# A change to a kernel

A Trainium2 kernel in Tile. Each change is traced through the code before it is run; then its result is given, and at the end why.

## The inputs

The reference program's inputs, by name, type and shape:

~~~text
x: float32 [16, 256, 256]
ctx_1024: float32 [16, 120, 256]
g_xattn: float32 [1]
g_ffn: float32 [1]
L0_xattn_pe: float32 [512, 64]
L0_xattn_W_in: float32 [256, 256]
L0_xattn_b_in: float32 [256]
L0_xattn_g_ln: float32 [256]
L0_xattn_beta_ln: float32 [256]
L0_xattn_Wp1: float32 [64, 320]
L0_xattn_bp1: float32 [320]
L0_xattn_Wp2: float32 [320, 256]
L0_xattn_bp2: float32 [256]
L0_xattn_a: float32 [1]
L0_xattn_g1: float32 [256]
L0_xattn_be1: float32 [256]
L0_xattn_W1a: float32 [256, 512]
L0_xattn_b1a: float32 [512]
L0_xattn_W1b: float32 [512, 256]
L0_xattn_b1b: float32 [256]
L0_xattn_g2: float32 [256]
L0_xattn_be2: float32 [256]
L0_xattn_W2a: float32 [256, 512]
L0_xattn_b2a: float32 [512]
L0_xattn_W2b: float32 [512, 256]
L0_xattn_b2b: float32 [256]
L0_ffn_Wm: float32 [256, 256]
L0_ffn_bm: float32 [256]
L0_ffn_expert_emb: float32 [32, 16]
L0_ffn_W1: float32 [16, 32, 128]
L0_ffn_b1: float32 [16, 128]
L0_ffn_W2: float32 [16, 128, 32]
L0_ffn_b2: float32 [16, 32]
L0_ffn_Wo: float32 [256, 256]
L0_ffn_bo: float32 [256]
~~~

## The kernel

This version passes the check below.

~~~python
from contextlib import ExitStack
from functools import partial
from itertools import chain
import concourse.bass as bass
import concourse.tile as tile
from concourse import mybir
from concourse.masks import make_identity
from concourse._compat import with_exitstack
FP = mybir.dt.float32
FR = mybir.dt.float32r
I32 = mybir.dt.int32
AF = mybir.ActivationFunctionType
ALU = mybir.AluOpType
AX = mybir.AxisListType
PSUM = bass.MemoryType.PSUM
DRAM = bass.MemoryType.DRAM
P = 128
B, L, D = 16, 256, 256
S = 120
SH = S // 2
LF = 512
DPOS = 64
DP1 = DPOS + D
DFF = 2 * D
NM = DFF // P
H, HD, E, I = 8, 32, 16, 128
NT = B * L // P
NB = 8
TB = 512
EPS = 1e-5
PW = 320
CH = 8
NK = D // CH
KST = 3 * HD + 2
GE = 2
AHEAD = 3
LOG2E = 1.4426950408889634
MAGIC = 1.5 * 2**23 + 127
EXP2 = (-0.00132646, 0.00967162, -0.05550735, 0.2402224, -0.69314698)
NH = 4
N1 = 4
BY_SCALAR = 8, 0, 0
FINISH = 8 * 3 * D
ROUTE = 8 * P + 12 * TB + 7 * TB + 4 * P
MLP = 8 * P + 24 * TB + 12 * NM * D
IDLE = 2 * TB
PARTS = 1, 1, 1
HALVES = ("turn", "first", "turn", "first"), ("conv", "second", "conv", "second")
SHARES = ("gpsimd", 0, 3), ("vector", 3, 2), ("vector", 5, 3)
AT = 5, 7, 9
SPARSE = 2
LAG = 2
LOAD = E + 2
LASTS = 20, 20
SWITCH = 20, 16
COLS, at = {}, 0
for name, n in (
    ("bp1", 3), ("bp2", 2), ("g1", 2), ("be1", 2), ("b1a", 4), ("g2", 2), ("be2", 2), ("b2a", 4),
    ("bm", 2), ("b2", 16), ("a", 1), ("g_xattn", 1), ("g_ffn", 1),
):
    COLS[name] = at
    at += n
NCOL = at
ROWS_Z = {n: i * D for i, n in enumerate(("b_in", "g_ln", "beta_ln"))}
ROWS = {n: i * D for i, n in enumerate(("b1b", "b2b", "bo"))}
NROW = 3 * D
@with_exitstack
def block_kernel(
    ctx: ExitStack, tc, x, ctx_t, pe_t, cols, rows_z, rows, W_in, Wp1, Wp2, W1a, W1b, W2a, W2b,
    Wm, emb, W1, b1, W2, Wo, out,
):
    nc = tc.nc
    dram = ctx.enter_context(tc.tile_pool(name="dram", bufs=1, space=DRAM))
    base = ctx.enter_context(tc.tile_pool(name="base", bufs=1))
    const = ctx.enter_context(tc.tile_pool(name="const", bufs=1))
    small = ctx.enter_context(tc.tile_pool(name="small", bufs=2))
    x_tiles = x.rearrange("(t p) d -> p t d", p=P)
    out_tiles = out.rearrange("(t p) d -> p t d", p=P)
    cv = const.tile([P, NCOL], FP, name="cv")
    ident = const.tile([P, P], FP, name="ident")
    rev = const.tile([P, E], FP, name="rev")
    Y = const.tile([P, NT, D], FP, name="Y")
    mv1 = const.tile([P, NT, 2], FP, name="mv1")
    mv2 = const.tile([P, NT, 2], FP, name="mv2")
    mv3 = const.tile([P, NT, 2], FP, name="mv3")
    def col(name, i=0, n=P):
        c = COLS[name] + i
        return cv[0:n, c : c + 1]
    def scalar(name, func):
        t = const.tile([P, 1], FP, name=f"s_{name}")
        nc.scalar.activation(t, col(name), func)
        return t
    def split(hi, lo, src, scale, eng=None):
        eng = eng or nc.vector
        eng.tensor_scalar(hi, src, scale, None, ALU.mult)
        nc.vector.scalar_tensor_tensor(lo, src, scale, hi.bitcast(FP), ALU.mult, ALU.subtract)
    def rsqrt_eps(name, v, n, parts=P, twice=False, pool=small):
        m = 2 * n if twice else n
        ve, r, t = (
            pool.tile([P, m], FP, name=f"{name}_{k}", tag=f"{name}_{k}", bufs=2)[0:parts]
            for k in ("ve", "r", "t")
        )
        nc.vector.tensor_scalar(ve[:, 0:n], v, EPS, None, ALU.add)
        if twice:
            nc.vector.tensor_scalar(ve[:, n:], v, 1 + EPS, EPS * EPS, ALU.mult, ALU.add)
        nc.vector.tensor_scalar(
            t.bitcast(I32), ve.bitcast(I32), 1, None, ALU.arith_shift_right
        )
        nc.vector.tensor_scalar(
            r.bitcast(I32), t.bitcast(I32), -1.0, float(0x5F3759DF), ALU.mult, ALU.add
        )
        for _ in range(3):
            nc.vector.scalar_tensor_tensor(t, r, -0.5, r, ALU.mult, ALU.mult)
            nc.vector.tensor_tensor(t, t, ve, ALU.mult)
            nc.vector.scalar_tensor_tensor(r, t, 1.5, r, ALU.add, ALU.mult)
        return r
    def stats(mv, i, src, parts=P):
        st = small.tile([P, 6], FP, name="bn", tag="bn", bufs=4)[0:parts]
        nc.vector.bn_stats(st, src)
        nc.vector.bn_aggr(mv[0:parts, i, :], st)
    def normed(dst, src, mv, t0, r, by_scalar):
        mean = mv[:, t0 : t0 + 4, 0]
        if by_scalar:
            off = small.tile([P, 4], FP, name="off", tag="off", bufs=4)
            nc.vector.scalar_tensor_tensor(off, mean, -1.0, r, ALU.mult, ALU.mult)
        for j in range(4):
            c = slice(j, j + 1)
            if by_scalar:
                nc.scalar.activation(
                    dst[:, j, :], src[:, j, :], AF.Identity, bias=off[:, c], scale=r[:, c]
                )
            else:
                nc.vector.tensor_scalar(
                    dst[:, j, :], src[:, j, :], mean[:, c], r[:, c], ALU.subtract, ALU.mult
                )
    def parted(dst, src, row, n):
        for j in range(0, 4, 4 // n):
            k = slice(j, j + 4 // n)
            nc.gpsimd.tensor_tensor(
                dst[:, k, :], src[:, k, :], row.unsqueeze(1).to_broadcast([P, 4 // n, D]), ALU.add
            )
    def three(out, pairs):
        n = len(pairs)
        for i, ((l_hi, l_lo), (r_hi, r_lo)) in enumerate(pairs):
            for j, (l, r) in enumerate(((l_hi, r_hi), (l_hi, r_lo), (l_lo, r_hi))):
                nc.tensor.matmul(
                    out=out, lhsT=l, rhs=r, start=(i == 0 and j == 0),
                    stop=(i == n - 1 and j == 2),
                )
    def shift_through(ps, w, be, b, dst):
        for m in range(NM):
            for k in range(2):
                nc.tensor.matmul(
                    out=ps[:, m : m + 1], lhsT=w[:, k, bass.ts(m, P)], rhs=col(be, k),
                    start=(k == 0), stop=(k == 1),
                )
            yield
        c = COLS[b]
        nc.vector.tensor_tensor(dst, ps[:, 0:NM], cv[:, c : c + NM], ALU.add)
    def pair(pool, name, shape, bufs=1):
        return tuple(
            pool.tile(shape, FR, name=f"{name}_{k}", tag=f"{name}_{k}", bufs=bufs)
            for k in ("hi", "lo")
        )
    places = [None]
    def turn(job, bank):
        places.append(places.pop(0))
        job.nt = places[0] or pair(base, "nt", [P, 2, TB])
        for k in range(2):
            ps = bank("turn")
            for j in range(4):
                nc.tensor.transpose(ps[:, bass.ts(j, P)], job.n[:, j, bass.ts(k, P)], ident)
            hi, lo = (t[:, k] for t in job.nt)
            nc.scalar.copy(hi, ps)
            nc.vector.tensor_tensor(lo, ps, hi.bitcast(FP), ALU.subtract)
            yield 4 * P
    def project(ps, job, w, m):
        hi, lo = job.nt
        c = bass.ts(m, P)
        three(ps, [((w[0][:, k, c], w[1][:, k, c]), (hi[:, k], lo[:, k])) for k in range(2)])
    behind = {}
    def first(job, bank, w, b, bh, by_table):
        job.s = []
        for m in range(NM):
            ps = bank("first")
            project(ps, job, w, m)
            hi, lo = pair(s_in[0], "s", [P, TB], s_in[1])
            job.s.append((hi, lo))
            f = base.tile([P, TB], FP, name="silu", tag="silu", bufs=2)
            if by_table:
                nc.scalar.activation(hi, ps, AF.Silu, bias=b[:, m : m + 1])
                behind["act"] = nc.scalar.activation(f, ps, AF.Silu, bias=b[:, m : m + 1])
            else:
                nc.scalar.activation(f, ps, AF.Tanh, bias=bh[:, m : m + 1], scale=0.5)
                nc.vector.tensor_scalar(f, f, 0.5, 0.5, ALU.mult, ALU.add)
                nc.vector.scalar_tensor_tensor(f, ps, b[:, m : m + 1], f, ALU.add, ALU.mult)
                nc.vector.tensor_copy(hi, f)
            eng = nc.vector if by_table and m >= NM // 2 else nc.gpsimd
            ins = eng.tensor_tensor(lo, f, hi.bitcast(FP), ALU.subtract)
            if eng is nc.gpsimd:
                behind["pool"] = ins
            yield 6 * TB
    def second(job, bank, v, done, wide):
        s = job.s
        def part(ps, j2, j, k, halves, whole):
            c = bass.ts(2 * j2 + j, P)
            for i, (l, r) in halves:
                nc.tensor.matmul(
                    out=ps[:, j, :], lhsT=s[k][l][:, c], rhs=v[r][:, k],
                    start=(k == 0 and i == 0 and not (whole and j)),
                    stop=(k == NM - 1 and i == 2 and not (whole and not j)),
                )
        halves = tuple(enumerate(((0, 0), (0, 1), (1, 0))))
        def two():
            return bank("second").rearrange("p (j d) -> p j d", j=2)
        if wide:
            both = [two(), two()]
            for k in range(NM):
                for h in (halves[:2], halves[2:]):
                    for j in range(4):
                        part(both[j // 2], j // 2, j % 2, k, h, True)
                if k < NM - 1:
                    yield
            for j2 in range(2):
                done(j2, both[j2])
            yield
            return
        for j2 in range(2):
            ps = two()
            for j in range(2):
                for k in range(NM):
                    part(ps, j2, j, k, halves, False)
                if j == 0:
                    yield 3 * NM * D
            done(j2, ps)
            yield 3 * NM * D
    class Mlp2:
        def __init__(self, i):
            self.i = i
        def norms(self):
            t0 = 4 * self.i
            for j in range(4):
                stats(mv2, t0 + j, Y[:, t0 + j, :])
            self.r = rsqrt_eps("r2", mv2[:, t0 : t0 + 4, 1], 4)
        def prep(self):
            t0 = 4 * self.i
            self.x = base.tile([P, 4, D], FP, name="xr", tag="xr")
            nc.sync.dma_start(self.x, x_tiles[:, t0 : t0 + 4, :])
            self.n = base.tile([P, 4, D], FP, name="n", tag="n")
            normed(self.n, Y[:, t0 : t0 + 4, :], mv2, t0, self.r, self.i < BY_SCALAR[1])
            nc.vector.scalar_tensor_tensor(
                self.x, Y[:, t0 : t0 + 4, :], tgx, self.x, ALU.mult, ALU.add
            )
            parted(self.x, self.x, tb2b, PARTS[0])
        def first(self, bank):
            return first(self, bank, w2, b2f, b2h, self.i < 2)
        def second(self, bank):
            t0 = 4 * self.i
            def done(j2, ps):
                y = Y[:, t0 + 2 * j2 : t0 + 2 * j2 + 2, :]
                nc.vector.scalar_tensor_tensor(
                    y, ps, tgx, self.x[:, 2 * j2 : 2 * j2 + 2, :], ALU.mult, ALU.add
                )
                for j in (t0 + 2 * j2, t0 + 2 * j2 + 1):
                    stats(mv3, j, Y[:, j, :])
            return second(self, bank, v2, done, self.i < 2)
    def exp(d, y, m, p):
        nc.vector.tensor_scalar(y, d, LOG2E, -126.0, ALU.mult, ALU.max)
        nc.vector.tensor_scalar(m, y, MAGIC, None, ALU.add)
        nc.vector.scalar_tensor_tensor(y, m, MAGIC, y, ALU.subtract, ALU.subtract)
        nc.vector.tensor_scalar(m.bitcast(I32), m.bitcast(I32), 23, None, ALU.logical_shift_left)
        nc.vector.tensor_scalar(p, y, EXP2[0], EXP2[1], ALU.mult, ALU.add)
        nc.vector.tensor_tensor(p, p, y, ALU.mult)
        for c in EXP2[2:]:
            nc.vector.scalar_tensor_tensor(p, p, c, y, ALU.add, ALU.mult)
        nc.vector.scalar_tensor_tensor(y, p, 1.0, m, ALU.add, ALU.mult)
    NG = 4 * H
    grp = [P, NG, E]
    g_d = {}
    class Route:
        def __init__(self, i):
            self.i = i
        def norms(self):
            t0 = 4 * self.i
            self.r = rsqrt_eps("r3", mv3[:, t0 : t0 + 4, 1], 4)
        def prep(self):
            t0 = 4 * self.i
            y = Y[:, t0 : t0 + 4, :]
            self.n = base.tile([P, 4, D], FP, name="n", tag="n")
            normed(self.n, y, mv3, t0, self.r, self.i < BY_SCALAR[2])
            parted(y, y, tbo, PARTS[2])
        def first(self, bank):
            self.t = pair(route, "t", [P, 2, TB])
            self.td = dram.tile([2, 2, HD, 4, TB], FP, name="t_d", tag="t_d", bufs=2)
            for q in range(2):
                hi, lo = (t[:, q] for t in self.t)
                ps = bank("first")
                project(ps, self, wm, q)
                nc.scalar.activation(hi, ps, AF.Identity, bias=col("bm", q))
                nc.vector.scalar_tensor_tensor(
                    lo, ps, col("bm", q), hi.bitcast(FP), ALU.add, ALU.subtract
                )
                for k, t in enumerate((hi, lo)):
                    nc.sync.dma_start(
                        self.td[q, k].rearrange("r h t -> h r t"), t.bitcast(FP)
                    )
                yield 6 * TB
        def second(self, bank):
            ps = bank("second")
            pairs = [((bd[0][:, q], bd[1][:, q]), tuple(t[:, q] for t in self.t)) for q in range(2)]
            three(ps, pairs)
            lgt = route.tile([P, TB], FP, name="gt", tag="gt")
            nc.scalar.copy(lgt, ps)
            lg = bank("turn")
            for j in range(4):
                nc.tensor.transpose(lg[:, bass.ts(j, P)], lgt[:, bass.ts(j, P)], ident)
            lg = lg.rearrange("p (j q n) -> p j q n", j=4, q=2)
            lg = lg.rearrange("p j q (g e) -> p (j q g) e", e=E)
            def t3(name):
                return route.tile(grp, FP, name=name, tag=name)
            def t2(name):
                return small.tile([P, NG], FP, name=name, tag=name)
            def wide(t):
                return t.unsqueeze(2).to_broadcast(grp)
            top = t2("top")
            nc.vector.tensor_reduce(top, lg, AX.X, ALU.max)
            d = t3("d")
            nc.vector.tensor_tensor(d, lg, wide(top), ALU.subtract)
            yield 7 * TB
            c, one = t3("c"), t3("one")
            ex = t3("ex")
            if self.i:
                exp(d, ex, c, one)
                yield
            else:
                nc.scalar.activation(ex, d, AF.Exp)
            revb = rev.unsqueeze(1).to_broadcast(grp)
            nc.vector.scalar_tensor_tensor(c, d, 0.0, revb, ALU.is_equal, ALU.mult)
            k1 = t2("k1")
            nc.vector.tensor_reduce(k1, c, AX.X, ALU.max)
            nc.vector.tensor_tensor(one, c, wide(k1), ALU.is_equal)
            yield
            nc.vector.scalar_tensor_tensor(d, one, -3e38, d, ALU.mult, ALU.add)
            nc.vector.tensor_reduce(top, d, AX.X, ALU.max)
            nc.vector.tensor_tensor(c, d, wide(top), ALU.is_equal)
            yield
            nc.vector.tensor_tensor(c, c, revb, ALU.mult)
            nc.vector.tensor_reduce(k1, c, AX.X, ALU.max)
            yield
            total = t2("total")
            nc.vector.tensor_reduce(total, ex, AX.X, ALU.add)
            rden = t2("rden")
            nc.vector.reciprocal(rden, total)
            nc.vector.tensor_tensor(d, c, wide(k1), ALU.is_equal)
            nc.gpsimd.tensor_tensor(one, one, d, ALU.add)
            nc.gpsimd.tensor_tensor(ex, ex, one, ALU.mult)
            nc.gpsimd.tensor_tensor(ex, ex, wide(rden), ALU.mult)
            self.ex = ex
            yield
            yield
        def last(self, bank):
            ex = self.ex
            ps = bank("turn")
            for j in range(4):
                nc.tensor.transpose(
                    ps[:, bass.ts(j, P)],
                    ex[:, 8 * j : 8 * j + 8, :].rearrange("p h e -> p (h e)"), ident,
                )
            gt = route.tile([P, TB], FP, name="gt", tag="gt")
            nc.vector.tensor_copy(gt, ps)
            gd = dram.tile([P, TB], FP, name="g_d", tag="g_d", bufs=2)
            nc.sync.dma_start(gd, gt)
            g_d[self.i] = gd
            yield 4 * P
    def some(gen, n=1):
        for _ in range(n):
            next(gen, None)
    def load_stacks(i, td):
        for q in range(2):
            t = stacks[(2 * i + q) % 3]
            for part, n in ((0, 2), (2 * HD, 1)):
                src = bass.AP(
                    tensor=td.tensor, offset=td.offset + 2 * q * HD * 4 * TB,
                    ap=[[4 * TB, n * HD], [1, 4 * TB]],
                )
                nc.sync.dma_start(
                    t[part : part + n * HD].rearrange("p h t -> p (h t)").bitcast(FP), src
                )
    with ExitStack() as ph:
        banks = {
            name: ph.enter_context(tc.tile_pool(name=f"b_{name}", bufs=2, space=PSUM))
            for name in ("turn", "first", "second", "conv")
        }
        def bank(name):
            return banks[name].tile([P, TB], FP, name=f"b_{name}", tag=f"b_{name}")
        early = ph.enter_context(tc.tile_pool(name="early", bufs=2, side="right"))
        s_in = early, NM + 2
        cst = ph.enter_context(ExitStack())
        conv_p = cst.enter_context(tc.tile_pool(name="conv_p", bufs=1, side="right"))
        front_st = ph.enter_context(ExitStack())
        front = front_st.enter_context(tc.tile_pool(name="front", bufs=1))
        zn = conv_p.tile([S, (D + 1) * B], FP, name="zn")
        w1 = tuple(early.tile([P, 2, DFF], FR, name=f"w1_{k}", bufs=1) for k in ("hi", "lo"))
        v1 = tuple(early.tile([P, NM, D], FR, name=f"v1_{k}", bufs=1) for k in ("hi", "lo"))
        filt_d = dram.tile([D, 2 * PW], FP, name="filt_d")
        xs, hankel = {}, {}
        bc = early.tile([P, NROW], FP, name="bc", bufs=1)
        def row(name):
            return bc[:, ROWS[name] : ROWS[name] + D]
        def load_x(i):
            xs[i] = early.tile([P, 4, D], FP, name="xb", tag="xb", bufs=3)
            queue = nc.gpsimd if 2 <= i <= N1 else nc.sync
            queue.dma_start(xs[i], x_tiles[:, 4 * i : 4 * i + 4, :])
        def hank_tile():
            return conv_p.tile([P, CH * L], FP, name="hk", tag="hk", bufs=NH)
        def load_hankel(n):
            t = hank_tile()[0:S].rearrange("p (c l) -> p c l", c=CH)
            for par in range(2):
                src = bass.AP(
                    tensor=filt_d.tensor,
                    offset=filt_d.offset + n * CH * 2 * PW + par * PW,
                    ap=[[1, SH], [2 * PW, CH], [1, L]],
                )
                nc.sync.dma_start(t[par * SH : (par + 1) * SH], src)
            hankel[n] = t
        def staged(src, k, n, queue):
            t = early.tile([P, 4 * D], FP, name="stage", tag="stage", bufs=2)
            t = t.rearrange("p (k n) -> p k n", n=n)[:, 0:k]
            queue.dma_start(t, src)
            return t
        f1, f2, *f3 = (hank_tile() for _ in range(NH))
        s1 = f1[:, 0 : 3 * LF].rearrange("p (m l) -> p m l", m=3)
        window = f1[:, 3 * LF :]
        pe_sb = f2[0:DPOS, 0:LF]
        wp1 = f2[0:DPOS, LF : LF + DP1]
        wp2 = f2[:, LF + DP1 : LF + DP1 + 3 * D].rearrange("p (m d) -> p m d", m=3)
        nc.sync.dma_start(cv, cols)
        nc.sync.dma_start(pe_sb, pe_t)
        nc.sync.dma_start(wp1, Wp1)
        nc.sync.dma_start(wp2[:, 0:2, :], Wp2[0 : 2 * P, :].rearrange("(c p) n -> p c n", p=P))
        nc.sync.dma_start(wp2[0:DPOS, 2, :], Wp2[2 * P : DP1, :])
        w_in = front.tile([P, 2, D], FP, name="w_in")
        nc.scalar.dma_start(w_in, W_in.rearrange("(c p) n -> p c n", p=P))
        ctx_r = ctx_t.rearrange("(c p) n -> p c n", p=P)
        ctx_sb = [
            t[:, 8 * S * g : 8 * S * (g + 1)].rearrange("p (c n) -> p c n", c=2)
            for t, g in ((f3[0], 0), (f3[0], 1), (f3[1], 0), (f3[1], 1))
        ]
        def load_ctx(g):
            nc.scalar.dma_start(ctx_sb[g], ctx_r[:, :, bass.ts(g, 4 * S)])
        load_ctx(0)
        bz = front.tile([P, 3 * D], FP, name="bz")
        nc.scalar.dma_start(bz, rows_z.partition_broadcast(P))
        load_x(0)
        for g in (1, 2, 3):
            load_ctx(g)
        w1a = staged(W1a.rearrange("(c p) n -> p c n", p=P), 2, DFF, nc.sync)
        nc.scalar.dma_start(bc, rows.partition_broadcast(P))
        w1b = staged(W1b.rearrange("(c p) n -> p c n", p=P), NM, D, nc.sync)
        load_x(1)
        for t, step, start in ((window, 1, 0), (rev, -1, E)):
            nc.gpsimd.iota(
                t, pattern=[[step, t.shape[1]]], base=start, channel_multiplier=0,
                allow_small_or_imprecise_dtypes=True,
            )
        make_identity(nc, ident)
        ones = front.tile([P, 8 * TB // P], FR, name="ones")
        nc.gpsimd.memset(ones.bitcast(FP), 1.0)
        nc.scalar.copy(ones, ones.bitcast(FP))
        unit = dram.tile([P, 8 * TB // P], FP, name="unit")
        nc.scalar.dma_start(unit, ones.bitcast(FP))
        pick = front.tile([2 * HD, S], FR, name="pick")
        nc.gpsimd.memset(pick.bitcast(FP), 0.0)
        for k in (0, HD):
            nc.gpsimd.memset(pick[k : k + 1].bitcast(FP), 1.0)
        nc.scalar.copy(pick, pick.bitcast(FP))
        b_in = front.tile([2 * HD, D], FR, name="b_in")
        nc.vector.tensor_copy(b_in, bz[0 : 2 * HD, 0:D])
        low = slice(HD, 2 * HD)
        nc.vector.tensor_tensor(b_in[low], bz[low, 0:D], b_in[low].bitcast(FP), ALU.subtract)
        nc.gpsimd.memset(zn[:, D * B :], 0.0)
        filt = front.tile([P, 2, 2, PW], FP, name="filt")
        nc.gpsimd.memset(filt, 0.0)
        ea = scalar("a", AF.Exp)
        tgx = scalar("g_xattn", AF.Tanh)
        tgf = scalar("g_ffn", AF.Tanh)
        nea = const.tile([P, 1], FP, name="nea")
        nc.vector.tensor_scalar(nea, ea, -1.0, None, ALU.mult)
        nc.scalar.activation(window, window, AF.Exp, scale=nea)
        for m, n in enumerate((P, P, DPOS)):
            ps = bank("second")
            nc.tensor.matmul(
                out=ps[0:n], lhsT=wp1[:, m * P : m * P + n], rhs=pe_sb, start=True, stop=True
            )
            nc.scalar.activation(s1[0:n, m, :], ps[0:n], AF.Silu, bias=col("bp1", m, n))
        for c in range(2):
            ps = bank("conv")
            for m, n in enumerate((P, P, DPOS)):
                nc.tensor.matmul(
                    out=ps, lhsT=wp2[0:n, m, bass.ts(c, P)], rhs=s1[0:n, m, :],
                    start=(m == 0), stop=(m == 2),
                )
            for par in range(2):
                nc.vector.scalar_tensor_tensor(
                    filt[:, c, par, SH - 1 + par : SH - 1 + par + LF // 2],
                    ps.rearrange("p (m r) -> p r m", r=2)[:, par, :],
                    col("bp2", c),
                    window.rearrange("p (m r) -> p r m", r=2)[:, par, :],
                    ALU.add, ALU.mult,
                )
            nc.sync.dma_start(
                filt_d[bass.ts(c, P), :], filt[:, c].rearrange("p r w -> p (r w)")
            )
        for n in range(NH):
            load_hankel(n)
        zn3 = zn[:, 0 : D * B].rearrange("s (d b) -> s b d", b=B)
        def zrow(name, n):
            o = ROWS_Z[name]
            return bz[0:S, o : o + D].unsqueeze(1).to_broadcast([S, n, D])
        class Context:
            def __init__(self, half):
                self.half = half
            def product(self):
                self.mv = front.tile([P, 8, 2], FP, name="mvz", tag="mvz", bufs=2)
                self.ps = []
                for t in range(4):
                    ps = bank(HALVES[self.half][t]).rearrange("p (j d) -> p j d", j=2)
                    self.ps.append(ps)
                    for j in range(2):
                        out = ps[0:S, j, :]
                        nc.tensor.matmul(out=out, lhsT=pick, rhs=b_in, start=True, stop=False)
                        for k in range(2):
                            nc.tensor.matmul(
                                out=out,
                                lhsT=ctx_sb[2 * self.half + t // 2][
                                    :, k, bass.ts(2 * (t % 2) + j, S)
                                ],
                                rhs=w_in[:, k, :], start=False, stop=(k == 1),
                            )
                    for j in range(2):
                        stats(self.mv, 2 * t + j, ps[0:S, j, :], S)
            def norm(self):
                mean, var = (self.mv[0:S, :, k] for k in range(2))
                rz = rsqrt_eps("rz", var, 8, S, pool=front)
                off = front.tile([P, 8], FP, name="offz", tag="offz", bufs=2)[0:S]
                nc.vector.scalar_tensor_tensor(off, mean, -1.0, rz, ALU.mult, ALU.mult)
                z = f3[self.half][0:S].rearrange("p (b d) -> p b d", d=D)
                for j in range(8):
                    c = slice(j, j + 1)
                    nc.scalar.activation(
                        z[:, j, :], self.ps[j // 2][0:S, j % 2, :], AF.Identity, bias=off[:, c],
                        scale=rz[:, c],
                    )
                for eng, j, n in SHARES:
                    eng = getattr(nc, eng)
                    part = z[:, j : j + n, :]
                    eng.tensor_tensor(part, part, zrow("g_ln", n), ALU.mult)
                    eng.tensor_tensor(
                        zn3[:, 8 * self.half + j : 8 * self.half + j + n, :], part,
                        zrow("beta_ln", n), ALU.add,
                    )
        done_k = 0
        done_b = 0
        class Mlp1:
            def __init__(self, i):
                self.i = i
            def norms(self):
                i = self.i
                if i + 1 < NB and i + 1 not in xs:
                    load_x(i + 1)
                self.x = xb = xs.pop(i)
                t0 = 4 * i
                for j in range(4):
                    stats(mv1, t0 + j, xb[:, j, :])
                var = mv1[:, t0 : t0 + 4, 1]
                self.r = rsqrt_eps("r1", var, 4, twice=True)
            def prep(self):
                i, t0, xb, both = self.i, 4 * self.i, self.x, self.r
                self.n = early.tile([P, 4, D], FP, name="n1", tag="n1")
                normed(self.n, xb, mv1, t0, both[:, 4:8], i >= BY_SCALAR[0])
                normed(xb, xb, mv1, t0, both[:, 0:4], True)
                parted(xb, xb, row("b1b"), PARTS[1])
            def first(self, bank):
                return first(self, bank, w1, b1f, None, True)
            def second(self, bank):
                def done(j2, ps):
                    nonlocal done_b
                    xb = self.x[:, 2 * j2 : 2 * j2 + 2, :]
                    t = 4 * self.i + 2 * j2
                    y = Y[:, t : t + 2, :]
                    d = done_k * CH
                    if d:
                        nc.vector.tensor_tensor(
                            xb[:, :, 0:d], ps[:, :, 0:d], xb[:, :, 0:d], ALU.add
                        )
                        nc.gpsimd.tensor_tensor(
                            y[:, :, 0:d], xb[:, :, 0:d], y[:, :, 0:d], ALU.mult
                        )
                    if d < D:
                        nc.vector.tensor_tensor(y[:, :, d:], ps[:, :, d:], xb[:, :, d:], ALU.add)
                    done_b += 1
                return second(self, bank, v1, done, True)
        y4 = Y.rearrange("p (b h) d -> p h b d", h=2)
        turned = {}
        def conv_mm(k):
            hk = hankel.pop(k)
            ps = bank("conv").rearrange("p (g l) -> p g l", g=2)
            for g in range(2):
                for c in range(4):
                    d = k * CH + 4 * g + c
                    nc.tensor.matmul(
                        out=ps[bass.ts(c, 2 * B), g, :], lhsT=zn[:, d * B : (d + 2) * B],
                        rhs=hk[:, 4 * g + c, :], start=True, stop=True,
                    )
            t = conv_p.tile([P, 2, L], FP, name="cvs", tag="cvs", bufs=2)
            nc.scalar.copy(t, ps)
            turned[k] = t
            if k + NH < NK:
                load_hankel(k + NH)
        def conv_turn(k):
            nonlocal done_k
            t = turned.pop(k)
            ps = bank("turn")
            for h in range(2):
                for g in range(2):
                    nc.tensor.transpose(
                        ps[:, bass.ts(2 * h + g, P)], t[:, g, bass.ts(h, P)], ident
                    )
            v = ps.rearrange("p (h d b) -> p h b d", h=2, d=CH)
            b = done_b
            for h in range(2):
                y = y4[:, h, :, bass.ts(k, CH)]
                if b:
                    nc.vector.tensor_tensor(y[:, 0:b], v[:, h, 0:b], y[:, 0:b], ALU.mult)
                if b < B:
                    nc.vector.tensor_copy(y[:, b:], v[:, h, b:B])
            done_k += 1
        def conv():
            for k in range(NK):
                conv_mm(k)
                if k:
                    conv_turn(k - 1)
                yield
            conv_turn(NK - 1)
            yield
        b1f, b2f, b2h = (const.tile([P, NM], FP, name=n) for n in ("b1f", "b2f", "b2h"))
        def folded(t, g, be, b, w, f):
            for _ in shift_through(bank("first"), t, be, b, f):
                yield
            for k in range(2):
                split(w[0][:, k], w[1][:, k], t[:, k], col(g, k))
        m0 = Mlp1(0)
        fold = folded(w1a, "g1", "be1", "b1a", w1, b1f)
        parts = Context(0), Context(1)
        m0.norms()
        m0.prep()
        parts[0].product()
        parts[0].norm()
        parts[1].product()
        _ = [0 for _ in turn(m0, bank)]
        some(fold, 9)
        parts[1].norm()
        nc.scalar.copy(v1[0], w1b)
        nc.gpsimd.tensor_tensor(v1[1], w1b, v1[0].bitcast(FP), ALU.subtract)
        for _ in m0.first(bank):
            pass
        tb2b = const.tile([P, D], FP, name="tb2b")
        nc.vector.tensor_scalar(tb2b, row("b2b"), tgx, None, ALU.mult)
        tbo = const.tile([P, D], FP, name="tbo")
        nc.vector.tensor_scalar(tbo, row("bo"), tgf, None, ALU.mult)
        front_st.close()
        late = ctx.enter_context(tc.tile_pool(name="late", bufs=1))
        w2 = pair(late, "w2", [P, 2, DFF])
        v2 = pair(late, "v2", [P, NM, D])
        def halves(parts, src):
            with tc.issue_after(behind["act"].ins):
                nc.scalar.copy(parts[0], src)
            with tc.issue_after(behind["pool"].ins):
                nc.gpsimd.tensor_tensor(parts[1], src, parts[0].bitcast(FP), ALU.subtract)
        def early_weights():
            t = staged(W2a.rearrange("(c p) n -> p c n", p=P), 2, DFF, nc.gpsimd)
            yield from folded(t, "g2", "be2", "b2a", w2, b2f)
            nc.vector.tensor_scalar(b2h, b2f, 0.5, None, ALU.mult)
            yield
            t = staged(W2b.rearrange("(c p) n -> p c n", p=P), NM, D, nc.gpsimd)
            halves(v2, t)
            yield
        def units(t):
            nc.sync.dma_start(
                t[3 * HD : KST].rearrange("p h t -> p (h t)").bitcast(FP),
                unit.rearrange("(r p) c -> r (p c)", r=2),
            )
        def late_weights():
            for t in stacks[:2]:
                units(t)
            t = staged(Wm.rearrange("(c p) n -> p c n", p=P), 2, D, nc.sync)
            halves(wm, t)
            t = early.tile([P, 4 * D], FP, name="stage", tag="stage", bufs=2)
            t = t.rearrange("p (q c) -> p q c", c=P)[:, 0:2]
            nc.gpsimd.memset(t, 0.0)
            for q in range(2):
                for g in range(4):
                    nc.sync.dma_start(t[bass.ts(g, HD), q, bass.ts(4 * q + g, E)], emb)
            halves(bd, t)
            yield
            for q in range(2):
                ee = slice(8 * q, 8 * q + 8)
                t = early.tile([P, 4 * D], FP, name="stage", tag="stage", bufs=2)
                t = t.rearrange("p (e i) -> p e i", i=I)[0:KST]
                for g in range(3):
                    nc.sync.dma_start(t[bass.ts(g, HD)], W1[ee].rearrange("e h i -> h e i"))
                for k in range(2):
                    nc.sync.dma_start(
                        t[3 * HD + k : 3 * HD + k + 1], b1[ee].unsqueeze(0)
                    )
                w = wst[0:KST, ee]
                low = slice(2 * HD, KST)
                top = slice(3 * HD, 3 * HD + 1)
                with tc.issue_after(behind["act"].ins):
                    nc.scalar.copy(w, t)
                yield
                with tc.issue_after(behind["pool"].ins):
                    nc.gpsimd.tensor_tensor(w[low], t[low], w[low].bitcast(FP), ALU.subtract)
                yield
                with tc.issue_after(behind["act"].ins):
                    nc.scalar.copy(w[top], t[top])
                yield
            t = staged(Wo.rearrange("(c p) n -> p c n", p=P), 2, D, nc.sync)
            halves(wo, t)
            nc.sync.dma_start(w2s, W2.rearrange("e i o -> i e o"))
            yield
        jobs = [m0] + [Mlp1(i) for i in range(1, NB)]
        route0 = Route(0)
        for n, job in zip(AT, (Mlp2(0), route0, Mlp2(1))):
            jobs.insert(n, job)
        side, weights = conv(), early_weights()
        since, every = 0, 1
        def mixed(gen, n=9):
            nonlocal since
            for _ in range(n):
                if next(gen, gen) is gen:
                    break
                since += 1
                if since % every == 0:
                    some(side)
                some(weights)
        jobs[1].norms()
        jobs[1].prep()
        for n, job in enumerate(jobs):
            nxt = jobs[n + 1 : n + 3]
            soon = nxt[1] if len(nxt) > 1 else None
            here = isinstance(soon, Mlp1) or (isinstance(soon, Mlp2) and n >= N1)
            if here:
                soon.norms()
            ahead = nxt[0].first(bank) if nxt else iter(())
            rest = job.second(bank)
            mixed(rest, 1)
            if nxt:
                mixed(turn(nxt[0], bank))
            for gen in (rest, ahead, rest, ahead):
                mixed(gen, 1)
            mixed(rest)
            if n == N1 - 1:
                some(side, NK + 1)
                cst.close()
                late2 = ctx.enter_context(tc.tile_pool(name="late2", bufs=1))
                route = ctx.enter_context(tc.tile_pool(name="route", bufs=1))
                wm = pair(late2, "wm", [P, 2, D])
                bd = pair(late2, "bd", [P, 2, P])
                wst = late2.tile([P, E, I], FR, name="wst")
                wo = pair(late2, "wo", [P, 2, D])
                w2s = late2.tile([I, E, HD], FP, name="w2s")
                stacks = [late2.tile([P, 4, TB], FR, name=f"stack{k}") for k in range(3)]
                places.append(tuple(stacks[2][:, 2 * k : 2 * k + 2] for k in range(2)))
                side, every = late_weights(), SPARSE
            if soon:
                if not here:
                    soon.norms()
                soon.prep()
            mixed(ahead)
            if n == AT[1] - 1:
                load_stacks(0, route0.td)
            if n == AT[1] + 1:
                mixed(route0.last(bank))
        some(side, 19)
        places[:] = [None]
        units(stacks[2])
    with ExitStack() as ph:
        def open_banks(name):
            pools.pop("aux", None)
            n = 2 if name == "aux" else 1
            pools[name] = sums.enter_context(tc.tile_pool(name=name, bufs=n, space=PSUM))
        pools = {
            name: ph.enter_context(tc.tile_pool(name=name, bufs=2, space=PSUM))
            for name in ("hps", "eo")
        }
        sums = ph.enter_context(ExitStack())
        third = None
        open_banks("aux")
        exps = ph.enter_context(tc.tile_pool(name="exps", bufs=1, side="right"))
        s_in = exps, NM
        combs, gates = {}, {}
        def bank(name):
            pool = pools.get("aux", pools["eo"])
            return pool.tile([P, TB], FP, name="aux", tag="eo" if pool is pools["eo"] else "aux")
        def load_gates(n):
            per = 2 * E // GE
            i, q, e = n // per, n % per // (E // GE), n % (E // GE) * GE
            t = exps.tile([P, GE, TB], FP, name="gates", tag="gates", bufs=4)
            src = bass.AP(
                tensor=g_d[i].tensor, offset=g_d[i].offset + (4 * q * E + e) * TB,
                ap=[[E * TB, 4], [0, HD], [1, GE * TB]],
            )
            nc.sync.dma_start(t.rearrange("p e t -> p (e t)"), src)
            gates[n] = t
        last = None
        def in_order(first, *others):
            nonlocal last
            with ExitStack() as st:
                if last is not None:
                    st.enter_context(tc.issue_after(last.ins))
                last = first()
            with tc.high_priority():
                for f in others:
                    with tc.issue_after(last.ins):
                        last = f()
        def hidden(i, q, e, g2):
            st = stacks[(2 * i + q) % 3]
            nonlocal third
            name = "hps"
            if third is not None:
                if third % 3 == 0:
                    name = "third"
                third += 1
            ps = pools[name].tile([I, 2, TB], FP, name=name, tag=name)
            def product(g):
                return nc.tensor.matmul(
                    out=ps[:, g, :], lhsT=wst[0:KST, e, :], rhs=st[0:KST, 2 * g2 + g, :],
                    start=True, stop=True,
                )
            in_order(*(partial(product, g) for g in range(2)))
            t = exps.tile([I, 2, TB], FP, name="hid", tag="hid", bufs=6)
            nc.scalar.activation(t, ps, AF.Gelu)
            return t
        def combine(n, i, q, e, hid):
            gs = gates[n // GE][:, e % GE, :]
            if e % GE == GE - 1:
                gates.pop(n // GE)
            eo = pools["eo"].tile([P, TB], FP, name="eo", tag="eo")
            def product(g):
                return nc.tensor.matmul(
                    out=eo[bass.ts(g, HD)], lhsT=w2s[:, e, :], rhs=hid[g // 2][:, g % 2, :],
                    start=True, stop=True,
                )
            in_order(*(partial(product, g) for g in range(4)))
            if e == 0:
                combs[i, q] = exps.tile([P, TB], FP, name="comb", tag="comb", bufs=2)
            comb = combs[i, q]
            to = comb if e == 0 else exps.tile([P, TB], FP, name="part", tag="part", bufs=2)
            nc.vector.scalar_tensor_tensor(to, eo, col("b2", e), gs, ALU.add, ALU.mult)
            if e:
                nc.gpsimd.tensor_tensor(comb, comb, to, ALU.add)
            if e == E - 1:
                high, low = combs[i, q] = pair(exps, "split", [P, TB], 2)
                nc.vector.tensor_copy(high, comb)
                eng = nc.gpsimd if i + 1 < NB else nc.vector
                eng.tensor_tensor(low, comb, high.bitcast(FP), ALU.subtract)
        def finish(i):
            comb = [combs.pop((i, q)) for q in range(2)]
            for j2 in range(2):
                t0 = 4 * i + 2 * j2
                ps = bank("second").rearrange("p (j d) -> p j d", j=2)
                for j in range(2):
                    c = bass.ts(2 * j2 + j, P)
                    three(ps[:, j, :], [
                        (tuple(t[:, c] for t in comb[q]), (wo[0][:, q], wo[1][:, q]))
                        for q in range(2)
                    ])
                yy = Y[:, t0 : t0 + 2, :]
                nc.vector.scalar_tensor_tensor(yy, ps, tgf, yy, ALU.mult, ALU.add)
                nc.sync.dma_start(out_tiles[:, t0 : t0 + 2, :], yy)
                yield FINISH // 2
        def pieces(i):
            if i:
                yield from finish(i - 1)
            beside = iter(())
            if i + 1 < NB:
                job = routes[i + 1] = Route(i + 1)
                job.norms()
                job.prep()
                yield from turn(job, bank)
                yield from job.first(bank)
                gates_of = job.second(bank)
                yield next(gates_of)
                beside = chain(gates_of, job.last(bank))
            if i + 2 < NB:
                job = Mlp2(i + 2)
                job.norms()
                job.prep()
                for w in chain(turn(job, bank), job.first(bank), job.second(bank)):
                    yield w + (next(beside, None) or 0)
            for w in beside:
                yield w or IDLE
        routes = {0: route0}
        per = 2 * E
        steps = [(i, q, e) for i in range(NB) for q in range(2) for e in range(E)]
        for n in range(AHEAD):
            load_gates(n)
        hids = {n: [hidden(*steps[n], g2) for g2 in range(2)] for n in range(LAG)}
        for n, step in enumerate(steps):
            i, s = n // per, n % per
            if i < NB - 1 and s in (0, SWITCH[i == NB - 2]) and n:
                sums.close()
                third = None if s == 0 else 0
                open_banks("aux" if s == 0 else "third")
            if s == 0:
                todo, used = pieces(i), 0
                whole = FINISH * (i > 0)
                if i + 1 < NB:
                    whole += ROUTE + (MLP if i + 2 < NB else 4 * IDLE)
            more = n + LAG < len(steps)
            if more:
                hids[n + LAG] = [hidden(*steps[n + LAG], 0)]
            while used * LASTS[i >= NB - 2] < whole * (s + 1):
                w = next(todo, None)
                if w is None:
                    break
                used += w
            if s == LOAD and i + 1 < NB:
                load_stacks(i + 1, routes[i + 1].td)
            combine(n, *step, hids.pop(n))
            if more:
                hids[n + LAG].append(hidden(*steps[n + LAG], 1))
            if n % GE == GE - 1 and n // GE + AHEAD < len(steps) // GE:
                load_gates(n // GE + AHEAD)
        some(finish(NB - 1), 3)
def kernel(**inputs):
    import numpy as np
    import concourse.bacc as bacc
    from concourse.bass_utils import run_bass_kernel_spmd
    given = {k: np.asarray(v) for k, v in inputs.items()}
    xa = {k[len("L0_xattn_") :]: v for k, v in given.items() if k.startswith("L0_xattn_")}
    ff = {k[len("L0_ffn_") :]: v for k, v in given.items() if k.startswith("L0_ffn_")}
    cols = np.zeros((P, NCOL), np.float32)
    def put(name, v):
        v = v.reshape(-1, v.shape[-1]) if v.ndim > 1 else v.reshape(-1, min(P, v.shape[0]))
        cols[: v.shape[1], COLS[name] : COLS[name] + v.shape[0]] = v.T
    put("bp1", xa["bp1"][: 2 * P])
    cols[: DP1 - 2 * P, COLS["bp1"] + 2] = xa["bp1"][2 * P :]
    for name in ("bp2", "g1", "be1", "b1a", "g2", "be2", "b2a"):
        put(name, xa[name])
    put("bm", ff["bm"])
    put("b2", np.tile(ff["b2"], (1, P // HD)))
    rows_z = np.concatenate([xa[k] for k in ("b_in", "g_ln", "beta_ln")])
    rows = np.concatenate([xa["b1b"], xa["b2b"], ff["bo"]])
    for name, v in (("a", xa["a"]), ("g_xattn", given["g_xattn"]), ("g_ffn", given["g_ffn"])):
        cols[:, COLS[name]] = v
    order = [2 * (SH - 1 - p) + par for par in range(2) for p in range(SH)]
    args = {
        "x": given["x"].reshape(B * L, D),
        "ctx_t": given["ctx_1024"][:, order, :].transpose(2, 0, 1).reshape(D, B * S),
        "pe_t": xa["pe"].T,
        "cols": cols,
        "rows_z": rows_z,
        "rows": rows,
        **{k: xa[k] for k in ("W_in", "Wp1", "Wp2", "W1a", "W1b", "W2a", "W2b")},
        "Wm": ff["Wm"],
        "emb": ff["expert_emb"],
        "W1": ff["W1"],
        "b1": ff["b1"],
        "W2": ff["W2"],
        "Wo": ff["Wo"],
    }
    nc = bacc.Bacc("TRN2", target_bir_lowering=False, num_devices=1)
    arrays, aps = {}, []
    for name, a in args.items():
        a = np.ascontiguousarray(a)
        arrays[f"in_{name}"] = a
        aps.append(
            nc.dram_tensor(
                f"in_{name}", a.shape, mybir.dt.from_np(a.dtype), kind="ExternalInput"
            ).ap()
        )
    aps.append(nc.dram_tensor("out_0", (B * L, D), FP, kind="ExternalOutput").ap())
    with tile.TileContext(nc, schedule_with_timeline_sim=True) as tc:
        block_kernel(tc, *aps)
    r = run_bass_kernel_spmd(nc, [arrays], core_ids=[0])
    return r.results[0]["out_0"].reshape(B, L, D)
~~~

## The check

Each version is built for the chip and then run in the instruction-level simulator with its race detector on. The run must end, and the outputs must be finite and agree with the reference within bounds. A version can fail by a data race, a semaphore race, a deadlock, NaN or inf, wrong values, a read of memory that it has not written, or a refusal by the build. The simulator fills memory that was never written with NaN and refuses most reads of bytes that still belong to an earlier tile. Tile gives a tile its slot at its first write; tiles of one tag take their slots in the order in which the code first writes them, while other ready work may be reordered; a deadlock over slots is found when the kernel is built.

## Change 1, to the kernel above

~~~diff
--- before.py
+++ after.py
@@ -47,7 +47,7 @@
 PARTS = 1, 1, 1
 HALVES = ("turn", "first", "turn", "first"), ("conv", "second", "conv", "second")
 SHARES = ("gpsimd", 0, 3), ("vector", 3, 2), ("vector", 5, 3)
-AT = 5, 7, 9
+AT = 6, 8, 9
 SPARSE = 2
 LAG = 2
 LOAD = E + 2
~~~

### Trace

1. Hunk 1: `AT` goes from `5, 7, 9` to `6, 8, 9`. It sets where `Mlp2(0)`, `route0` and `Mlp2(1)` enter `jobs`, and the trips `n == AT[1] - 1` (`load_stacks`) and `n == AT[1] + 1` (`route0.last`). Touched: tags `n`, `xr`, `n1`, `nt`, `s`, `r2`, `r3`, `places`, `stacks[2]`, `mv3`, `Y`.

2. The lists. M is `Mlp1`, A is `Mlp2`, R is `route0`.
Old: M0 M1 M2 M3 M4 A0 M5 R M6 A1 M7.
New: inserting at 6 gives M0..M5 A0 M6 M7; at 8 gives M0..M5 A0 M6 R M7; at 9 gives M0 M1 M2 M3 M4 M5 A0 M6 R A1 M7. So A0 is 6, R is 8, A1 is 9, and R and A1 are now neighbours, where M6 lay between them before.

3. Trip n does: `soon.norms()` for job n+2 if `here`, `second` of job n interleaved with `turn` and part of `first` of job n+1, then `soon.prep()`, then `mixed(ahead)`.
n=4: second M4, turn M5, norms and prep A0 (`here` holds, as n >= N1 = 4).
n=5: second M5, turn A0, prep M6.
n=6: second A0, turn M6, norms and prep R.
n=7: norms A1, second M6, turn R, first R, prep A1, `load_stacks(0, route0.td)`.
n=8: second R, turn A1, prep M7, first A1.
n=9: second A1, turn M7, `route0.last`.
n=10: second M7.

4. Are the inputs written before each read? A0 reads `Y[:, 0:4]` at n=4; the convolution is drained at n=3 by `some(side, NK + 1)`, and M0 finished at n=0. R reads `mv3[:, 0:4]` at n=6 after `mixed(rest)`, which has run both `done` calls of A0. A1 reads `Y[:, 4:8]`, complete since n=3. `route0.td` is made in `first`, exhausted at n=7 before `load_stacks`. `self.ex` is set at n=8, read at n=9. All five reads follow their writers.

5. Does tag `n` (pool `base`, one slot) now clash? A0's `n` is written at n=4 and last read by `turn` at n=5. R's is written at n=6 and read at n=7 by `mixed(turn(nxt[0], bank))`. A1's is written later in n=7 by `soon.prep()`, after that turn. Each write follows the last reader of the previous tile, so no cycle forms. Tag `xr`: A0 holds it from n=4 to its `done` at n=6, and A1 takes it at n=7.

6. Where does each `job.nt` land? `places` is `[None]` until n=3 appends S, the halves of `stacks[2]`, after that trip's turn. Each turn runs `places.append(places.pop(0))` and takes `places[0]`. n=4 (M5): S. n=5 (A0): `nt`. n=6 (M6): S. n=7 (R): `nt`. n=8 (A1): S. n=9 (M7): `nt`. `load_stacks(0, ...)` writes `stacks[0]` and `stacks[1]` only, so S is untouched by it. The last read of S is A1's `first` at n=8, before `units(stacks[2])` after the loop. The parity depends on n alone; only the occupant changes.

7. Are R's weights `wm` and `bd` ready? `late_weights` starts as `side` at n=3, and its first step writes both. R's `first` moves from n=6 to n=7, later than before. `w2` and `v2` come from `early_weights`, and A0 also moves one trip later. Neither read is brought forward.

8. Tag `s` has NM + 2 = 6 slots a half. At n=5, A0's `first` writes two `s` pairs beside M5's four: the order is rest, turn, rest, ahead, rest, ahead, rest, so six at most, and all of M5's are freed by the final `mixed(rest)`. At n=8, `rest` is `Route.second`, which holds no `s`; M6's four were released at n=7, and A1 takes four. At n=9, A1's four and M7's first two make six. The count never exceeds the slots.

9. `Route.second` at n=8 beside A1. It yields once with `7 * TB`, then five bare times for i=0; the calls 1+1+1+9 exhaust it. Its `lg` bank of tag `turn` is read for `top` and `d` before the first yield, so A1's two turn banks get slots. `done` of A1 at n=9 writes `mv3[:, 4:8]`, which `Route(1)` reads in the second phase. Tag `gt`: `lgt` is finished at n=8, and `gt` is written at n=9.

10. Tags `xb` (3 slots) and `n1` (2). M7's norms run at n=8; `xs[7]` was loaded by M6's norms at n=5. At n=5 the load of x7 comes while x5, x6 are live and x4 ended at n=4: three slots. At n=3, x6 is loaded by M5's norms while x3, x4, x5 are live, so it waits for M3's `done` in the same trip. It is on `nc.sync` and M3's `second` needs no later sync transfer; Hankel loads behind it only feed `conv`. M3's banks are `second`, so x3 frees once the GpSimd multiply in `done` has read it, and that multiply also reads `Y`, which `conv_turn` writes. This four-deep case at n=3 is not new in kind: at n=1, x4 loads while x1, x2, x3 are live, and the scheduler may reorder ready work; but at n=3 the sync queue also carries `load_hankel`. The `mixed` steps of trip 3 interleave `conv_mm`, whose Hankel tiles were requested NH = 4 steps earlier, before the x6 load, so `done` does not depend on that load.

11. The riskiest new access is the x6 load at n=3, closed by the NH lookahead; next is A1's `n`, closed by the turn preceding `soon.prep()`. No fault is established, and the forecast is a pass, with a slot deadlock as the residual risk.

Verdict before the run: it passes the check (chance of passing: 80 in 100).

### Result

The version passed the check.

## Why change 1 passed

A near version read memory that it had not written, or went out of bounds:

~~~text
RuntimeError: Attempt to read data for sbuf tensor mv3_72 (id: 12) accessed memory that's uninitialized
~~~

From that version to this one:

~~~diff
--- before.py
+++ after.py
@@ -48,5 +48,5 @@
 HALVES = ("turn", "first", "turn", "first"), ("conv", "second", "conv", "second")
 SHARES = ("gpsimd", 0, 3), ("vector", 3, 2), ("vector", 5, 3)
-AT = 5, 6, 8
+AT = 6, 8, 9
 SPARSE = 2
 LAG = 2
~~~

The rule comes from the code: in trip n the loop prepares job n+2 (`soon = nxt[1]`), after `mixed(rest)` has exhausted `second` of job n. `Route.norms` reads `mv3[:, t0 : t0 + 4, 1]`, and the only writer of `mv3` is `stats(mv3, j, Y[:, j, :])` in the `done` of `Mlp2.second`. So `route0` must stand at least two places after `Mlp2(0)`.

With `AT = 6, 8, 9`, `Mlp2(0)` is job 6 and `route0` is job 8. In trip 6, `here` is false for a `Route`, so `soon.norms()` runs after `mixed(rest)`, which has run both `done` calls and written `mv3[:, 0:4]`. The gap of two is the smallest that works, and the original `5, 7, 9` has the same gap.

With `AT = 5, 6, 8`, `Mlp2(0)` is job 5 and `route0` is job 6. `route0.norms()` then comes in trip 4, one trip before `Mlp2(0).second`, when nothing has written `mv3`. The message names an uninitialized read of `mv3_72` but no instruction; the reader is likely the first `tensor_scalar` of `rsqrt_eps("r3", ...)`.

The adjacency of `route0` and `Mlp2(1)` is harmless, because `soon.prep()` writes tag `n` after `turn` has read the previous tile. The pass is a simulator result; a chip run is not run.

The trace in hindsight. Step 4 decided it: "R reads `mv3[:, 0:4]` at n=6 after `mixed(rest)`".

Step 10 is false in "at n=3 the sync queue also carries `load_hankel`" and "Hankel loads behind it". Each of trips 0 to 2 advances `conv` ten steps (4 + 2 + 4), so `conv_mm(27)` traces the last load, `load_hankel(31)`, in trip 2; none follows the x6 load in code order. Step 11's credit to "the NH lookahead" stands, since the lookahead is why `conv_mm(30)` and `conv_mm(31)` in trip 3 use tiles already requested in trip 2, but it ranked that load above the `mv3` read, where the near version failed.

Step 10 also leaned on a guess about scheduler reordering. The result settles the residual doubt: the build found no slot deadlock over `xb`.

To carry over. When a change moves jobs within a list whose loop prepares job n+2 during trip n, write out the new list and check that each job's first read, here `mv3`, comes after its writer in code order, which here is the same trip, after `mixed(rest)`.
